# A change to a kernel

A Trainium2 kernel in raw Bass. Each change is traced through the code before it is run; then its result is given, and at the end why.

## The inputs

From the reference program:

~~~python
kernel_name = 'mk_adaln_d1_jaxref_r4_289a54'
~~~

The reference program's inputs, by name, type and shape:

~~~text
L0_attn_hidden_states: float32 [2, 2048, 512]
L0_attn_q_w: float32 [512, 512]
L0_attn_q_b: float32 [512]
L0_attn_k_w: float32 [512, 512]
L0_attn_k_b: float32 [512]
L0_attn_v_w: float32 [512, 512]
L0_attn_v_b: float32 [512]
L0_attn_o_w: float32 [512, 512]
L0_attn_o_b: float32 [512]
L0_ffn_lut: float32 [16]
L0_ffn_gate_idx: int32 [1376, 512]
L0_ffn_up_idx: int32 [1376, 512]
L0_ffn_down_idx: int32 [512, 1376]
L0_c: float32 [2, 512]
L0_wmod: float32 [512, 3072]
~~~

## The kernel

This version passes the check below. Parts that the changes do not touch are left out, as marked.

~~~python
from contextlib import ExitStack
import concourse.bass as bass
from concourse import mybir
ALU = mybir.AluOpType
ACT = mybir.ActivationFunctionType
AX = mybir.AxisListType
F32 = mybir.dt.float32
F16 = mybir.dt.float16
U32 = mybir.dt.uint32
I32 = mybir.dt.int32
RMAX = bass.bass_isa.ReduceOp.max
P = 128
BATCHES, SEQ, HID = 2, 2048, 512
HEADS = 16
HEAD = HID // HEADS
INTER = 1376
TABLE = 16
KC = HID // P
GROUP = 512
TILES = GROUP // P
GROUPS = BATCHES * SEQ // GROUP
PER_BATCH = SEQ // GROUP
FC = -(-INTER // P)
TAIL = INTER - (FC - 1) * P
OUTS = 2 * TILES + KC
LN_EPS = 1e-5
ATTN_EPS = 1e-6
# ... lines 28 to 35 stand in the diff
    ("pick", "r", "m1", "b", 5), ("pick", "c", "m1", "d", 7), ("leaf", "b", 4, None, 8), ("leaf", "d", 5, None, 9),
    ("pick", "r", "m2", "c", 9), ("pick", "b", "m1", "d", 11), ("leaf", "c", 6, None, 12), ("leaf", "d", 7, None, 13),
    ("bit", "m0", 8, None, 15), ("pick", "c", "m1", "d", 15), ("pick", "b", "m2", "c", 17),
# ... lines 39 to 41 left out
STEPS = len(LOOK_STEPS)
C_MAX, C_AMAX, C_POW, C_INV = 0, 8, 16, 24
S_K, S_V, S_Q, S_H1, S_H2, S_LUT, S_M0, S_M1 = range(8)
C_SPLIT, C_INV_K, C_INV_V, C_INV_Q, C_NEG_Q, C_INV_G, C_HID, C_INV_D, C_INV_O, C_TMP = 32, 33, 34, 35, 36, 37, 38, 39, 40, 42
def adaln_kernel(nc, x, qwT, qb, kwT, kb, vwT, vb, owT, ob, lut, gateT, upT, downT, cT, wmod, out):
    with ExitStack() as ctx:
        def sb(name, shape, dt):
            return ctx.enter_context(nc.sbuf_tensor(name, shape, dt))
        def sem(name):
            return ctx.enter_context(nc.semaphore(name))
        def part(arena, start, dt, *dims):
            n = 1
            for d in dims:
                n *= d
            words = n * (2 if dt == F16 else 4) // 4
            v = arena[:, start:start + words]
            if dt != U32:
                v = v.bitcast(dt)
            if len(dims) == 2:
                v = v.rearrange("p (a b) -> p a b", a=dims[0])
            elif len(dims) == 3:
                v = v.rearrange("p (a b c) -> p a b c", a=dims[0], b=dims[1])
            elif len(dims) == 4:
                v = v.rearrange("p (a b c d) -> p a b c d", a=dims[0], b=dims[1], c=dims[2])
            return v
        tile_w = KC * GROUP
        arena = sb("arena", [P, 4 * tile_w], U32)
        w_ffn = sb("w_ffn", [P, PIECES * GROUP], U32)
# ... lines 70 to 73 left out
        xn2 = part(arena, 2 * tile_w, F32, TILES, HID)
        ffn = w_ffn[:, :].bitcast(F16).rearrange("p (j w k n h) -> p j w k n h", j=FC, w=PARTS, k=KC, h=2)
        ffn_idx = w_ffn[:, :].bitcast(I32).rearrange("p (j w k n) -> p j w k n", j=FC, w=PARTS, k=KC)
        look_buf = sb("look_buf", [P, len(LOOK_BUFS), GROUP], U32)
# ... lines 78 to 85 stand in the diff
                     + [v[:, i * 2 * GROUP:(i + 1) * 2 * GROUP] for v in (arena, qn_words) for i in range(2)])
        owt = [qn_words.bitcast(F32).rearrange("p (k n) -> p k n", k=KC), part(look_flat, 0, F32, KC, HID)]
        hid_f = sb("hid_f", [P, 2, GROUP], F32)
        att_T = [hid_f[:, 0].rearrange("p (k n) -> p k n", k=KC), part(look_flat, tile_w, F32, KC, P)]
        m_tmp = [hid_f[:, 1], part(look_flat, tile_w + HID, F32, 1, HID)[:, 0]]
# ... lines 91 to 98 stand in the diff
        kp = part(shared, 2 * v_w, F32, 2, HID)
        k_t = part(shared, 2 * v_w + 2 * HID, F32, 1, HID)[:, 0]
        k_e = part(shared, 2 * v_w + 3 * HID, F32, 1, HID)[:, 0]
        q_e = part(shared, 2 * v_w + 4 * HID, F32, 1, HID)[:, 0]
# ... lines 103 to 110 left out
        vb_row = sb("vb_row", [P, HID], F32)
        obga = sb("obga", [P, BATCHES, HID], F32)
        ga_row = sb("ga_row", [P, BATCHES, HID], F32)
# ... lines 114 to 120 stand in the diff
        lut_f = part(look_flat, at + 48, F32, 1, TABLE)[:, 0]
        lut_s = part(look_flat, at + 64, F32, 1, TABLE)[:, 0]
        modm = sb("modm", [P, 4, KC, BATCHES], F32)
# ... lines 124 to 132 left out
        rstd = sb("rstd", [P, TILES], F32)
        nmr = sb("nmr", [P, TILES], F32)
        half = sb("half", [P, TILES], F32)
        bank = [ctx.enter_context(nc.psum_tensor(f"bank{i}", [P, HID], F32)) for i in range(8)]
        kv_bank = [bank[6 + i][:, 0:2 * (P + 1)].rearrange("p (k n) -> p k n", k=2) for i in range(2)]
        qp_dram = nc.dram_tensor("qp_dram", (GROUPS, P, KC * GROUP), F32, kind="Internal").ap()
        def sems(names):
            return (sem(n) for n in names.split())
        c_in, lut_in, rows_in, idx_first, idx_rest = sems("c_in lut_in rows_in idx_first idx_rest")
        raw_in = [sem(f"raw{n}_in") for n in "kvq"]
        mod_in = [sem(f"mod{m}_in") for m in range(6)]
# ... lines 144 to 151 stand in the diff
        stats_raw, stats_done, ve_done, rstd_done, nmr_done, xn_done = sems(
            "stats_raw stats_done ve_done rstd_done nmr_done xn_done")
        xT_done, h_f_done, h_done, proj_done = sems("xT_done h_f_done h_done proj_done")
        k_read, k_neg, k_pos, k_act, kp_done, v_read = sems("k_read k_neg k_pos k_act kp_done v_read")
        q_neg, q_read, q_act, qp_done, qp_out = sems("q_neg q_read q_act qp_done qp_out")
        kv_done, kv_read = sems("kv_done kv_read")
        look, looked = sems("look looked")
        waited = sem("waited")
        q0_in, q_in, qs_done, z_done, z_read, rec_done, qn_f_done, qn_hi_done, qn_done = sems(
            "q0_in q_in qs_done z_done z_read rec_done qn_f_done qn_hi_done qn_done")
        o_done, xob_done, x1_done, stats2_raw, stats2_done, ve2_done, rstd2_done, nmr2_done, xn2_done = sems(
            "o_done xob_done x1_done stats2_raw stats2_done ve2_done rstd2_done nmr2_done xn2_done")
        x2T_done, h2_f_done, h2_done = sems("x2T_done h2_f_done h2_done")
        gate_done, up_done, silu_g_done, hid_f_done, hid_hi_done, hid_done, down_done = sems(
            "gate_done up_done silu_g_done hid_f_done hid_hi_done hid_done down_done")
        y_read, y_done = sems("y_read y_done")
        stored = [sem("stored0"), sem("stored1")]
        block = ctx.enter_context(nc.Block())
        xv = x.rearrange("b (g t p) d -> (b g) p t d", t=TILES, p=P)
        ov = out.rearrange("b (g t p) d -> (b g) p t d", t=TILES, p=P)
        def chunked(w, k=KC):
            return w.rearrange("(k p) n -> p k n", k=k)
        def flat(v):
            return v.rearrange("p k n -> p (k n)")
        def c1(i):
            return sc[:, bass.ds(i, 1)]
# ... lines 178 to 181 left out
        def wait_apart(eng, s, n):
            eng.wait_ge(s, n)
            eng.sem_inc(waited, 1)
# ... lines 185 to 190 stand in the diff
        @block.sync
        def _(sp):
            primed(sp, ((qp_out, 16),))
            sp.dma_start(ct, chunked(cT)).then_inc(c_in, 16)
            sp.dma_start(lut_f, lut.partition_broadcast(P)).then_inc(lut_in, 16)
            def load_mod(m):
                sp.dma_start(mod_raw[m], chunked(wmod[:, m * HID:(m + 1) * HID])).then_inc(mod_in[m], 16)
            load_mod(1)
            load_mod(0)
# ... lines 200 to 214 stand in the diff
                    sp.dma_start(ffn_idx[:, j, w, :, 0:m], chunked(src[:, j * P:j * P + m])).then_inc(s, 16)
                sp.dma_start(ffn_idx[0:m, j, 2].rearrange("p k n -> p (k n)"), downT[j * P:j * P + m, :]).then_inc(s, 16)
            sp.wait_ge(w_split, 2)
# ... lines 218 to 226 stand in the diff
            def stage_a(g, par, load):
                if load:
                    sp.wait_ge(xT_done, 4 * g + 4)
# ... lines 230 to 238 stand in the diff
            sp.dma_start(xg[:, 0], xv[0]).then_inc(x_in[0], 16)
            stage_a(6, 0, False)
            sp.wait_ge(proj_done, OUTS * 7 + 2 * OUTS)
# ... lines 242 to 245 left out
            sp.dma_start(flat(qp[:]), qp_dram[1]).then_inc(q_in, 16)
            sp.wait_ge(x2T_done, 8)
            sp.dma_start(xg[:, 1], xv[1]).then_inc(x_in[1], 16)
            def stage_b(g, par, load):
                if load:
                    sp.wait_ge(qn_f_done, 4 * g + 8)
                    sp.dma_start(flat(qp[:]), qp_dram[g + 2]).then_inc(q_in, 16)
                sp.wait_ge(y_done, 4 * g + 8)
                sp.dma_start(ov[g], xg[:, par]).then_inc(stored[par], 16)
                if load:
                    sp.wait_ge(stored[par], 16 * (g // 2 + 1))
                    sp.dma_start(xg[:, par], xv[g + 2]).then_inc(x_in[par], 16)
            stage_b(0, 0, True)
            sp.wait_ge(looked, 4)
            sp.dma_start(owt[1], chunked(owT)).then_inc(ow_in[1], 16)
# ... lines 261 to 269 left out
        def _(pool):
# ... lines 271 to 273 left out
            def link(ins):
                step[0] += 1
                ins.then_inc(pool_step, 1)
                pool.wait_ge(pool_step, step[0])
# ... lines 278 to 286 left out
            def all_max(n, count):
                pool.wait_ge(maxed, count)
                pool.partition_all_reduce(c1(C_AMAX + n), c1(C_MAX + n), P, RMAX).then_inc(reduced, 1)
                pool.wait_ge(reduced, count)
            def norm(n, ready, s_ve, s_rstd, s_nmr):
                wait_apart(pool, ready, 4 * n + 4)
                pool.tensor_scalar(ve[:], mv[:, :, 1], 1.0, LN_EPS, ALU.mult, ALU.add).then_inc(s_ve, 1)
                pool.wait_ge(s_ve, n + 1)
                pool.tensor_tensor(rstd[:], ve[:], half[:], ALU.pow).then_inc(s_rstd, 1)
                wait_apart(pool, s_rstd, n + 1)
                pool.tensor_scalar(nmr[:], mv[:, :, 0], -1.0, 0.0, ALU.mult, ALU.add).then_inc(s_nmr, 1)
                pool.wait_ge(s_nmr, 2 * n + 3)
                pool.tensor_tensor(nmr[:], nmr[:], rstd[:], ALU.mult).then_inc(s_nmr, 1)
                wait_apart(pool, s_nmr, 2 * n + 4)
            def xn_a(n, par):
                norm(n, stats_done, ve_done, rstd_done, nmr_done)
                for t in range(TILES):
                    pool.tensor_scalar(xg[:, par, t], xg[:, par, t], rstd[:, t:t + 1], nmr[:, t:t + 1],
                                       ALU.mult, ALU.add).then_inc(xn_done, 1)
# ... lines 306 to 314 left out
            def stage_a(g, par, more, extra={}):
                for o in range(OUTS):
                    if o < 2 * TILES and o % 2 == 1:
                        kp_out(g, o // 2)
                    if more and o == 4:
                        xn_a(g + 1, 1 - par)
                    if o >= 2 * TILES:
                        qp_sum(g, o - 2 * TILES)
                    if more and 7 <= o < 11:
                        h_lo_a(g + 1, 1 - par, o - 7)
                    run(extra, o)
# ... lines 326 to 329 left out
            def xob(n, par):
                wait_apart(pool, x_in[par], 64 + 16 * (n // 2 + 1))
                wait_apart(pool, obga_ready, n // PER_BATCH + 1)
                for t in range(TILES):
                    pool.tensor_tensor(xg[:, par, t], xg[:, par, t], obga[:, n // PER_BATCH], ALU.add).then_inc(xob_done, 1)
            def xn_b(n, par, rows):
                norm(n, stats2_done, ve2_done, rstd2_done, nmr2_done)
                wait_apart(pool, x2T_done, 4 * n + 4)
                for t in range(TILES):
                    pool.tensor_scalar(rows[:, t], xg[:, par, t], rstd[:, t:t + 1], nmr[:, t:t + 1],
                                       ALU.mult, ALU.add).then_inc(xn2_done, 1)
            def h_lo_b(n, par, c):
# ... lines 342 to 366 stand in the diff
            xn_b(0, 0, xg[:, 1])
            for c in range(KC):
                h_lo_b(0, 0, c)
            def hid_lo(g, j):
                m, i = rows_of(j), j % 2
                pool.wait_ge(hid_hi_done, FC * g + j + 1)
                pool.tensor_tensor(hid[0:m, i, 1], hid_f[0:m, i], hid[0:m, i, 0], ALU.subtract).then_inc(hid_done, 1)
            def stage_b(g, par, more, extra={}):
                n, np = g + 1, 1 - par
                before = {1: [lambda: qn_lo(n, 0)], 2: [lambda: qn_lo(n, 1)], 3: [lambda: qn_lo(n, 2), lambda: xob(n, np)],
# ... lines 377 to 385 left out
                for t in range(TILES):
                    pool.wait_ge(y_read, 4 * g + t + 5)
                    pool.tensor_tensor(xg[:, par, t], xg[:, par, t], y_t[:, t % 2], ALU.add).then_inc(y_done, 1)
# ... lines 389 to 399 left out
        def _(act):
# ... lines 401 to 428 left out
            def q_acts(g, c):
# ... lines 430 to 433 left out
                src = bank[2 + c]
# ... lines 435 to 438 left out
            def stage_a(g, par, more, extra={}):
                for o in range(OUTS):
                    if o < 2 * TILES and o % 2 == 1:
                        k_acts(g, o // 2)
                        v_out(g, o // 2)
                    if o >= 2 * TILES:
                        q_acts(g, o - 2 * TILES)
                    if more and 6 <= o < 10:
                        h_a(g + 1, 1 - par, o - 6)
                    run(extra, o)
            def den(n, c):
# ... lines 450 to 452 left out
                act.activation(qn_f[:, c % 2], bank[c % 2][:], ACT.Copy, bias=ATTN_EPS / SEQ).then_inc(z_read, 1)
            def qn_hi(n, c):
# ... lines 455 to 457 left out
                act.activation(qn[:, 0, c], qn_f[:, c % 2], ACT.Copy).then_inc(qn_hi_done, 1)
            def h_b(n, par, c):
                b = n // PER_BATCH
                act.wait_ge(x2T_done, 4 * n + c + 5)
                act.wait_ge(h2_done, 4 * n + c + 3)
# ... lines 463 to 479 stand in the diff
                                  10: [lambda: qn_hi(0, 2)]})
            qn_hi(0, 3)
            for c in range(KC):
                h_b(0, 0, c)
            def silu_gate(g, j):
                m = rows_of(j)
                act.wait_ge(gate_done, FC * g + j + 1)
                act.wait_ge(hid_f_done, FC * g + FC + last_use(j))
                act.activation(silu_g[0:m, j % 2], bank[6][0:m], ACT.Silu, scale=c1(C_INV_G)[0:m]).then_inc(silu_g_done, 1)
            def hid_hi(g, j):
                m, i = rows_of(j), j % 2
                act.wait_ge(hid_f_done, FC * g + j + 1 + FC)
                act.wait_ge(down_done, FC * g + FC + last_use(j))
                act.activation(hid[0:m, i, 0], hid_f[0:m, i], ACT.Copy).then_inc(hid_hi_done, 1)
            def stage_b(g, par, more):
                n, np = g + 1, 1 - par
                before = {0: [lambda: den(n, 0)], 1: [lambda: qn_hi(n, 0), lambda: den(n, 1)],
# ... lines 497 to 508 left out
            with act.Fori(0, 2) as pair:
                for par in range(2):
                    stage_b(2 * pair + (2 + par), par, True)
            stage_b(6, 0, True)
# ... lines 513 to 519 stand in the diff
                ins.then_inc(dve_step, 1)
                dve.wait_ge(dve_step, step[0])
            def pow2(n):
# ... lines 523 to 525 left out
                link(dve.tensor_scalar(c1(C_INV + n).bitcast(U32), bits, EXPONENT, EXPONENT,
                                       ALU.bitwise_and, ALU.bitwise_xor))
            def absmax(src, n):
# ... lines 529 to 536 stand in the diff
                link(dve.tensor_scalar(flat(whi[:, i]), flat(raw[i]), c1(C_SPLIT), None, ALU.mult))
                dve.scalar_tensor_tensor(flat(wlo[:, i]), flat(raw[i]), c1(C_SPLIT), flat(whi[:, i]),
                                         ALU.mult, ALU.subtract).then_inc(w_split, 1)
                if n != S_K:
                    inverse(col, n)
            def inverse(col, n):
                link(dve.scalar_tensor_tensor(c1(col), c1(C_POW + S_H1), 2.0 ** -23, c1(C_POW + n), ALU.mult, ALU.mult))
            def mod_columns(s, n):
                src = bank[7 - s // 2][:, 0:2 * KC * BATCHES].rearrange("p (s k b) -> p s k b", s=2, k=KC)
                dve.tensor_scalar(mods[:, s], src[:, 0], 1.0, None, ALU.add)
                link(dve.tensor_scalar(mods[:, s + 1], src[:, 1], 1.0, 0.0, ALU.mult, ALU.add))
                absmax(mods[:, s:s + 2], n)
            def mod_scale(s, n):
                pow2(n)
                link(dve.tensor_scalar(c1(C_SPLIT), c1(C_INV + n), 2.0 ** 8, None, ALU.mult))
                link(dve.tensor_scalar(modm[:, s:s + 2].rearrange("p a b c -> p (a b c)"),
                                       mods[:, s:s + 2].rearrange("p a b c -> p (a b c)"), c1(C_SPLIT), None, ALU.mult))
            def stats_a(n, par):
                dve.wait_ge(x_in[par], 16 * (n // 2 + 1))
                dve.wait_ge(nmr_done, 2 * n + 2)
                for t in range(TILES):
                    dve.bn_stats(stats[:, t], xg[:, par, t]).then_inc(stats_raw, 1)
                for t in range(TILES):
                    wait_apart(dve, stats_raw, 4 * n + t + 1)
                    dve.bn_aggr(mv[:, t], stats[:, t]).then_inc(stats_done, 1)
            dve.wait_ge(lut_in, 16)
            absmax(lut_f, S_LUT)
            for b in range(BATCHES):
                dve.memset(kv[:, b].rearrange("p k n -> p (k n)"), 0.0).then_inc(dve_step, 1)
                step[0] += 1
            dve.wait_ge(silu_done, 1)
            for b in range(BATCHES):
                for k in range(KC):
                    dve.tensor_copy(silu_cr[:, k, b], silu_c[:, k, b:b + 1].to_broadcast([P, P])).then_inc(rep_done, 1)
            dve.wait_ge(reduced, 1)
            pow2(S_LUT)
            link(dve.tensor_scalar(c1(C_SPLIT), c1(C_INV + S_LUT), 2.0 ** 13, None, ALU.mult))
            link(dve.tensor_scalar(lut_s, lut_f, c1(C_SPLIT), None, ALU.mult))
            link(dve.tensor_copy(tab_h[:, :, 0], lut_s))
            link(dve.tensor_tensor(tab_h[:, :, 1], lut_s, tab_h[:, :, 0], ALU.subtract))
# ... lines 577 to 606 stand in the diff
                link(dve.tensor_scalar(size, row.bitcast(U32), MAGNITUDE, None, ALU.bitwise_and))
                link(dve.tensor_scalar(sign.bitcast(F32), sign.bitcast(F32), 2.0, -1.0, ALU.mult, ALU.add))
                link(dve.scalar_tensor_tensor(row, size.bitcast(F32), 0.25, sign.bitcast(F32), ALU.max, ALU.mult))
            def look_step(p, wide, i, done):
                kind, dst, a, b, need = LOOK_STEPS[i]
                words = w_ffn[:, bass.ds(p * GROUP, GROUP * (2 if wide else 1))]
                def buf(k):
                    k = LOOK_BUFS.index(k)
                    return look_wide[k] if wide else look_buf[:, k]
                if done + need:
                    dve.wait_ge(look, done + need)
                if kind == "bit":
                    ins = dve.tensor_scalar(buf(dst), words, a, None, ALU.bitwise_and)
                elif kind == "ones":
                    ins = dve.tensor_scalar(buf(dst).bitcast(I32), words.bitcast(I32), 31, 31,
                                            ALU.logical_shift_left, ALU.arith_shift_right)
                elif kind == "leaf":
                    ins = dve.tensor_scalar(buf(dst), buf("m0"), tab_x[:, a:a + 1], tab[:, 2 * a:2 * a + 1],
                                            ALU.bitwise_and, ALU.bitwise_xor)
                elif kind == "store":
                    ins = dve.tensor_copy(words, buf(a))
# ... lines 628 to 641 stand in the diff
                dve.scalar_tensor_tensor(k_t, bank[2 + 2 * t % 4][:], c1(C_INV_K), kb_row[:],
                                         ALU.mult, ALU.add).then_inc(k_read, 1)
            def kv_sum(g):
                dve.wait_ge(kv_done, 4 * g + 8)
                for i in range(2):
# ... lines 647 to 653 stand in the diff
                    run(extra, (o, 0))
                    if o < 2 * TILES and o % 2 == 0:
                        k_out(g, o // 2)
# ... lines 657 to 664 stand in the diff
                link(dve.reciprocal(krec[:], krec[:]))
                for c in range(KC):
                    a = kv[:, b, c, 0:P]
                    link(dve.scalar_tensor_tensor(a, a, krec[:, c:c + 1], vb_row[:, c * P:(c + 1) * P], ALU.mult, ALU.add))
                    link(dve.tensor_tensor(a, a, same_head[:], ALU.mult))
                dve.sem_inc(att_done, 1)
            def m_attT(b):
                dve.wait_ge(attT_done, b + 1)
                dve.tensor_copy(att_T[b], bank[0][:].rearrange("p (k n) -> p k n", k=KC)).then_inc(attT_read, 1)
            def m_out(b, c):
                dve.wait_ge(m_done, b * KC + c + 1)
                dve.tensor_tensor(m_full[:, b * KC + c], bank[(c + 1) % 2][:], ga_row[:, b], ALU.mult).then_inc(m_read, 1)
# ... lines 677 to 679 left out
            def m_scale(b):
                dve.wait_ge(reduced, 7 + b)
# ... lines 682 to 689 left out
            def o_bias(b):
                link(dve.tensor_tensor(obga[:, b], obga[:, b], ga_row[:, b], ALU.mult))
                dve.sem_inc(obga_ready, 1)
            def qs_all(n, q, s, count):
                dve.wait_ge(s, count)
                for c in range(KC):
                    dve.tensor_scalar(q[:, c], q[:, c], ksq[:, n // PER_BATCH, c:c + 1], None, ALU.mult).then_inc(qs_done, 1)
            def qn_full(n, q, c):
# ... lines 698 to 701 left out
                dve.scalar_tensor_tensor(qn_f[:, c % 2], q[:, c], 2.0 ** 15, qn_f[:, c % 2],
                                         ALU.mult, ALU.mult).then_inc(qn_f_done, 1)
            def x1_tile(n, par, t):
# ... lines 705 to 707 left out
                dve.scalar_tensor_tensor(xg[:, par, t], bank[t % 2][:], c1(C_INV_O + n // PER_BATCH), xg[:, par, t],
                                         ALU.mult, ALU.add).then_inc(x1_done, 1)
                dve.wait_ge(x1_done, k)
                if t == 0:
                    dve.wait_ge(nmr2_done, 2 * n + 2)
                dve.bn_stats(stats[:, t], xg[:, par, t]).then_inc(stats2_raw, 1)
# ... lines 714 to 733 stand in the diff
                3: [lambda: m_cut(0, 2)], 4: [lambda: m_cut(0, 3), lambda: dve.sem_inc(m_ready, 1)],
                5: [lambda: qn_full(0, q0, 0)], 6: [lambda: clamp(ga_row[:, 1])], 7: [lambda: qn_full(0, q0, 1)],
                8: [lambda: o_bias(1), lambda: clamp(gb_row[:, 0])], 10: [lambda: clamp(gb_row[:, 1])], 9: [lambda: qn_full(0, q0, 2)]})
# ... lines 737 to 739 left out
            def hid_full(g, j):
# ... lines 741 to 743 left out
                dve.wait_ge(up_done, k + 2 * FC)
                dve.wait_ge(hid_done, FC * g + FC + last_use(j))
                dve.scalar_tensor_tensor(hid_f[0:m, i], bank[7][0:m], c1(C_HID)[0:m], silu_g[0:m, i],
                                         ALU.mult, ALU.mult).then_inc(hid_f_done, 1)
            def y_tile(g, t):
                k = 4 * g + t + 1
                dve.wait_ge(y_done, k + 2)
                dve.scalar_tensor_tensor(y_t[:, t % 2], bank[2 + t][:], c1(C_INV_D), gb_row[:, g // PER_BATCH],
                                         ALU.mult, ALU.mult).then_inc(y_read, 1)
            def stage_b(g, par, more, load, looks=False, extra={}, early={}):
                n, np = g + 1, 1 - par
                before = {5: [lambda: x1_tile(n, np, 1)], 6: [lambda: x1_tile(n, np, 3)]}
                after = {0: [lambda: qn_full(n, qp, 0)], 1: [lambda: qn_full(n, qp, 1)], 2: [lambda: qn_full(n, qp, 2)],
                         3: [lambda: qn_full(n, qp, 3)], 4: [lambda: x1_tile(n, np, 0)], 5: [lambda: x1_tile(n, np, 2)]}
                for j in range(FC):
# ... lines 759 to 762 left out
                    if more:
                        run(after, j)
                    run(extra, j)
# ... lines 766 to 772 stand in the diff
                        if j == FC - 2:
                            dve.wait_ge(look, LOOK_B0 * STEPS)
                            dve.sem_inc(looked, 1)
                dve.wait_ge(down_done, FC * g + 2 * FC)
# ... lines 777 to 780 left out
            stage_b(1, 1, True, True, extra={
                2: [lambda: m_att(1)], 6: [lambda: m_attT(1)], 7: [lambda: m_out(1, 2), lambda: m_out(1, 3), lambda: m_max(1)],
                8: [lambda: m_scale(1)], 9: [lambda: m_cut(1, 0), lambda: m_cut(1, 1)],
                10: [lambda: m_cut(1, 2), lambda: m_cut(1, 3), lambda: dve.sem_inc(m_ready, 1)]},
# ... lines 785 to 791 left out
        def _(pe):
            primed(pe, ((proj_done, 2 * OUTS), (kv_done, 4), (o_done, 4), (x2T_done, 4), (up_done, 2 * FC), (down_done, FC)))
            def three(dst, pairs, start=True, stop=True):
                last = None
                for i, ((a_hi, a_lo), (b_hi, b_lo)) in enumerate(pairs):
                    first, end = start and i == 0, stop and i == len(pairs) - 1
                    pe.matmul(dst, a_hi, b_hi, start=first, stop=False)
                    pe.matmul(dst, a_hi, b_lo, start=False, stop=False)
                    last = pe.matmul(dst, a_lo, b_hi, start=False, stop=end)
                return last
            def turn(src, c, done):
                for t in range(TILES):
                    last = pe.transpose(bank[c % 2][:, t * P:(t + 1) * P], src[:, t, c * P:(c + 1) * P], ident[:])
# ... lines 805 to 810 left out
            def out_a(g, par, o):
# ... lines 812 to 828 left out
                three(bank[2 + o % 4][:], pairs).then_inc(proj_done, 1)
            def kv_a(g, t):
                pe.wait_ge(kp_done, 4 * g + t + 5)
                pe.wait_ge(v_read, 4 * g + t + 1)
                if t == 0:
                    pe.wait_ge(kv_read, 2 * g + 2)
                for c in range(KC):
                    n = P + 1
                    at = (c % 2) * n
# ... lines 838 to 846 stand in the diff
                        if late and o == 7:
                            pe.wait_ge(m_read, KC)
                        xT_a(g + 1, 1 - par, o - late - 6)
                    run(extra, o)
            def m_turn(b):
                pe.wait_ge(att_done, b + 1)
                if b == 0:
                    pe.wait_ge(h_f_done, 4 * 6 + 3 + 4)
                else:
                    pe.wait_ge(x1_done, 4 * 2 + 3)
                for c in range(KC):
                    last = pe.transpose(bank[0][:, c * P:(c + 1) * P], kv[:, b, c, 0:P], ident[:])
                last.then_inc(attT_done, 1)
            def m_prod(b, c):
                if c == 0:
                    pe.wait_ge(ow_in[b], 16)
                    pe.wait_ge(attT_read, b + 1)
                    if b == 0:
                        pe.wait_ge(h_f_done, 4 * 6 + 4 + 4)
# ... lines 866 to 870 left out
            def z_piece(n, q, c):
# ... lines 872 to 876 left out
                pe.matmul(bank[c % 2][:], same_head[:], q[:, c], start=True, stop=True).then_inc(z_done, 1)
            def o_piece(n, t):
# ... lines 879 to 888 left out
                three(bank[t % 2][:], pairs).then_inc(o_done, 1)
            def t_piece(n, rows, c):
# ... lines 891 to 896 left out
                turn(rows, c, x2T_done)
            def columns(slot, s):
                pe.wait_ge(mod_in[s], 16)
# ... lines 900 to 916 stand in the diff
            pe.wait_ge(pool_step, 3 + P // HEAD)
# ... lines 918 to 935 stand in the diff
                                  3: [lambda: z_piece(0, q0, 0)], 4: [lambda: z_piece(0, q0, 1)],
                                  6: [lambda: z_piece(0, q0, 2)], 8: [lambda: z_piece(0, q0, 3)]})
            for t in range(TILES):
# ... lines 939 to 946 left out
            def gate(g, par, j):
                if j == 0:
                    pe.wait_ge(h2_done, 4 * g + 8)
                pe.wait_ge(silu_g_done, FC * g + j + 1)
                gate_up(g, par, j, 0, bank[6]).then_inc(gate_done, 1)
            def up(g, par, j):
                pe.wait_ge(hid_f_done, FC * g + FC + j)
                gate_up(g, par, j, 1, bank[7]).then_inc(up_done, 1)
            def down(g, j):
                m, i = rows_of(j), j % 2
                pe.wait_ge(hid_done, FC * g + j + 1 + FC)
# ... lines 958 to 960 left out
                for t in range(TILES):
                    pairs = [((hid[0:m, i, 0, t * P:(t + 1) * P], hid[0:m, i, 1, t * P:(t + 1) * P]),
                              (w_down[0:m, :, 0], w_down[0:m, :, 1]))]
                    last = three(bank[2 + t][:], pairs, start=(j == 0), stop=(j == FC - 1))
# ... lines 965 to 1003 left out
def kernel(**inputs):
# ... lines 1005 to 1012 left out
    laid = dict(
        x=a("L0_attn_hidden_states"),
        qwT=t("L0_attn_q_w"), qb=np.ascontiguousarray(a("L0_attn_q_b").reshape(KC, P).T), kwT=t("L0_attn_k_w"), kb=a("L0_attn_k_b"),
# ... lines 1016 to 1029 left out
~~~

## The check

Each version is built for the chip and then run in the instruction-level simulator with its race detector on. The run must end, and the outputs must be finite and agree with the reference within bounds. A version can fail by a data race, a semaphore race, a deadlock, NaN or inf, wrong values, a read of memory that it has not written, or a refusal by the build. The simulator fills memory that was never written with NaN and refuses most reads of bytes that still belong to an earlier tile. The race detector takes semaphore waits and drains, with what follows from them, as order. Queue order serves between TensorE's matmuls and transposes, except in the row-tile case below; on another engine it does not order a compute instruction's write after an earlier compute instruction's read, whatever the distance. It also counts as data races, when nothing orders them, two engines on one PSUM bank and 32-partition quadrant, reads included; two matmuls from different row tiles of one tiling mode into one bank and quadrant; and two Pool instructions in which different Q7 cores both read or both write the same 16 partitions, the cores being counted from each operand's start partition. A wait on an engine's compute instruction covers its earlier compute instructions. Most reads of SBUF or PSUM bytes last written under another tensor's name are refused, padding included.

## Change 1, to the kernel above

~~~diff
--- before.py
+++ after.py
@@ -28,8 +28,8 @@
 EXPONENT, MAGNITUDE = 0x7F800000, 0x7FFFFFFF
 PARTS = 3
 PIECES = FC * PARTS
-LOOK_A, LOOK_A6 = 4, 3
-LOOK_B0 = PIECES - 6 * LOOK_A - LOOK_A6
+LOOK_0, LOOK_PAIR, LOOK_5, LOOK_6 = 6, 7, 4, 3
+LOOK_B0 = PIECES - LOOK_0 - 2 * LOOK_PAIR - LOOK_5 - LOOK_6
 LOOK_STEPS = [
     ("bit", "m1", 2, None, 0), ("bit", "m2", 4, None, 0), ("ones", "m0", None, None, 0),
     ("leaf", "b", 1, None, 3), ("leaf", "r", 0, None, 3), ("leaf", "c", 2, None, 3), ("leaf", "d", 3, None, 3),
@@ -78,8 +78,6 @@
         look_flat = look_buf[:, :, :].rearrange("p a b -> p (a b)")
         raw = [part(w_ffn, i * tile_w, F32, KC, HID) for i in range(3)]
         mod_raw = {m: part(w_ffn, (3 + i) * tile_w, F32, KC, HID) for i, m in enumerate((1, 0, 2, 5, 4))}
-        mod_raw[3] = part(look_flat, 0, F32, KC, HID)
-        silu_cr = part(arena, 0, F32, KC, BATCHES, P)
         qn = sb("qn", [P, 2, KC, GROUP], F16)
         qn_words = qn[:, :, :, :].rearrange("p a b c -> p (a b c)").bitcast(U32)
         look_wide = ([look_flat[:, i * 2 * GROUP:(i + 1) * 2 * GROUP] for i in range(3)]
@@ -91,8 +89,10 @@
         xg = sb("xg", [P, 2, TILES, HID], F32)
         h = sb("h", [P, 2, 2, KC, GROUP], F16)
         q0 = h[:, 0].rearrange("p a b c -> p (a b c)").bitcast(F32).rearrange("p (k n) -> p k n", k=KC)
+        silu_cr = hid_f[:, :, :].rearrange("p i (k m) -> p (i k) m", k=KC).rearrange("p (k b) m -> p k b m", k=KC)
         h_f = sb("h_f", [P, 2, GROUP], F32)
         qp = sb("qp", [P, KC, GROUP], F32)
+        mod_raw[3] = qp[:, :, :]
         shared = sb("shared", [P, 2 * KC * (P + 1) + 5 * GROUP], U32)
         v_w = KC * (P + 1)
         v_one = part(shared, 0, F32, 2, KC, P + 1)
@@ -114,7 +114,7 @@
         gb_row = sb("gb_row", [P, BATCHES, HID], F32)
         qb_col = sb("qb_col", [P, KC], F32)
         qb_neg = sb("qb_neg", [P, KC], F32)
-        at = tile_w
+        at = 3 * 2 * GROUP
         ct = part(look_flat, at, F32, KC, BATCHES)
         silu_c = part(look_flat, at + 8, F32, KC, BATCHES)
         mods = part(look_flat, at + 16, F32, 4, KC, BATCHES)
@@ -144,8 +144,8 @@
         ow_in = [sem("ow0_in"), sem("ow1_in")]
         consts, silu_done, rep_done, cols_done, rows_done, rows_read = sems(
             "consts silu_done rep_done cols_done rows_done rows_read")
-        maxed, reduced, dve_step, pool_step, h1_ready, v_ready, q_ready, obga_ready, w_split = sems(
-            "maxed reduced dve_step pool_step h1_ready v_ready q_ready obga_ready w_split")
+        maxed, reduced, dve_step, pool_step, h1_ready, q_ready, obga_ready, w_split = sems(
+            "maxed reduced dve_step pool_step h1_ready q_ready obga_ready w_split")
         att_done, attT_done, attT_read, m_done, m_read, m_ready = sems(
             "att_done attT_done attT_read m_done m_read m_ready")
         x_in = [sem("x_in0"), sem("x_in1")]
@@ -185,6 +185,7 @@
         def run(extra, at):
             for piece in extra.get(at, ()):
                 piece()
+        ROW_BANK, COL_BANK = (2, 3, 0, 1), (7, 0)
         def primed(eng, pairs):
             for s, n in pairs:
                 eng.sem_inc(s, n)
@@ -200,15 +201,15 @@
             sp.dma_start(xg[:, 0], xv[0]).then_inc(x_in[0], 16)
             sp.dma_start(raw[0], chunked(kwT)).then_inc(raw_in[0], 16)
             load_mod(2)
-            load_mod(5)
             sp.dma_start(raw[1], chunked(vwT)).then_inc(raw_in[1], 16)
             for row, src in ((kb_row[:], kb), (vb_row[:], vb), (obga[:, 0], ob), (obga[:, 1], ob)):
                 sp.dma_start(row, src.partition_broadcast(P)).then_inc(rows_in, 16)
             sp.dma_start(qb_col[:], qb).then_inc(rows_in, 16)
+            sp.dma_start(raw[2], chunked(qwT)).then_inc(raw_in[2], 16)
+            load_mod(5)
+            sp.dma_start(xg[:, 1], xv[1]).then_inc(x_in[1], 16)
             load_mod(4)
             load_mod(3)
-            sp.dma_start(raw[2], chunked(qwT)).then_inc(raw_in[2], 16)
-            sp.dma_start(xg[:, 1], xv[1]).then_inc(x_in[1], 16)
             def load_indices(j, s):
                 m = rows_of(j)
                 for w, src in ((0, gateT), (1, upT)):
@@ -218,9 +219,11 @@
             load_indices(0, idx_first)
             load_indices(1, idx_first)
             sp.wait_ge(w_split, 3)
+            for j in (2, 3):
+                load_indices(j, idx_rest)
             sp.wait_ge(rows_done, 4)
             sp.wait_ge(cols_done, 2)
-            for j in range(2, FC):
+            for j in range(4, FC):
                 if j == FC - 1:
                     sp.wait_ge(consts, 2)
                 load_indices(j, idx_rest)
@@ -230,9 +233,11 @@
                     sp.dma_start(xg[:, par], xv[g + 2]).then_inc(x_in[par], 16)
                 sp.wait_ge(qp_done, 4 * g + 8)
                 sp.dma_start(qp_dram[g], flat(qp[:])).then_inc(qp_out, 16)
-            with sp.Fori(0, 3) as pair:
-                for par in range(2):
-                    stage_a(2 * pair + par, par, True)
+            stage_a(0, 0, True)
+            with sp.Fori(0, 2) as pair:
+                for par in (1, 0):
+                    stage_a(2 * pair + (2 - par), par, True)
+            stage_a(5, 1, True)
             sp.wait_ge(looked, 1)
             sp.dma_start(owt[0], chunked(owT)).then_inc(ow_in[0], 16)
             sp.wait_ge(xT_done, 4 * 6 + 4)
@@ -342,25 +347,30 @@
                 pool.wait_ge(h2_f_done, 4 * n + c + 5)
                 pool.tensor_tensor(h[:, par, 1, c], h_f[:, c % 2], h[:, par, 0, c], ALU.subtract).then_inc(h2_done, 1)
             all_max(S_LUT, 1)
-            xn_a(0, 0)
-            pool.wait_ge(xn_done, 4)
+            norm(0, stats_done, ve_done, rstd_done, nmr_done)
             all_max(S_K, 2)
             all_max(S_H1, 3)
+            all_max(S_V, 4)
             for c in range(KC):
                 h_lo_a(0, 0, c)
             pool.wait_ge(h_done, 8)
-            all_max(S_V, 4)
-            all_max(S_H2, 5)
-            all_max(S_Q, 6)
-            pool.wait_ge(cols_done, 2)
-            pool.memset(w_ffn[:, (FC - 1) * PARTS * GROUP:PIECES * GROUP], 0).then_inc(consts, 1)
-            with pool.Fori(0, 3) as pair:
-                for par in range(2):
-                    stage_a(2 * pair + par, par, True)
+            all_max(S_Q, 5)
+            def h2_max():
+                pool.wait_ge(xn_done, 4 * 1 + 4)
+                all_max(S_H2, 6)
+            def clear_tail():
+                pool.wait_ge(cols_done, 2)
+                pool.memset(w_ffn[:, (FC - 1) * PARTS * GROUP:PIECES * GROUP], 0).then_inc(consts, 1)
+            stage_a(0, 0, True, {5: [h2_max, clear_tail]})
+            with pool.Fori(0, 2) as pair:
+                for par in (1, 0):
+                    stage_a(2 * pair + (2 - par), par, True)
+            stage_a(5, 1, True)
             def m0_max():
-                pool.wait_ge(kp_done, 4 * 6 + 8)
+                pool.wait_ge(h_done, 4 * 7 + 8)
+                pool.wait_ge(qp_done, 4 * 6 + 8)
                 all_max(S_M0, 7)
-            stage_a(6, 0, True, {7: [m0_max]})
+            stage_a(6, 0, True, {11: [m0_max]})
             stage_a(7, 1, False, {2: [lambda: xob(0, 0)], 6: [lambda: qn_lo(0, 0)], 8: [lambda: qn_lo(0, 1)],
                                   10: [lambda: qn_lo(0, 2)]})
             qn_lo(0, 3)
@@ -463,17 +473,24 @@
                 if c == 0:
                     act.wait_ge(up_done, FC * n + FC)
                 h_chunk(par, c, h2_f_done, modm[:, 2, c, bass.ds(b, 1)], modm[:, 3, c, bass.ds(b, 1)])
+            def row_out(i):
+                act.wait_ge(rows_done, i + 1)
+                act.activation((ga_row, gb_row)[i // 2][:, i % 2], bank[ROW_BANK[i]][:], ACT.Copy).then_inc(rows_read, 1)
+            act.wait_ge(nmr_done, 4)
+            for t in range(TILES):
+                act.activation(xg[:, 0, t], xg[:, 0, t], ACT.Identity, bias=nmr[:, t:t + 1],
+                               scale=rstd[:, t:t + 1]).then_inc(xn_done, 1)
             act.wait_ge(h1_ready, 1)
             for c in range(KC):
                 h_a(0, 0, c)
-            for i in range(4):
-                act.wait_ge(rows_done, i + 1)
-                act.activation((ga_row, gb_row)[i // 2][:, i % 2], bank[2 + i][:], ACT.Copy).then_inc(rows_read, 1)
-            act.wait_ge(v_ready, 1)
+            row_out(0)
+            row_out(1)
             act.wait_ge(q_ready, 1)
-            with act.Fori(0, 3) as pair:
-                for par in range(2):
-                    stage_a(2 * pair + par, par, True)
+            stage_a(0, 0, True, {2: [lambda: row_out(2)], 3: [lambda: row_out(3)]})
+            with act.Fori(0, 2) as pair:
+                for par in (1, 0):
+                    stage_a(2 * pair + (2 - par), par, True)
+            stage_a(5, 1, True)
             stage_a(6, 0, True)
             stage_a(7, 1, False, {4: [lambda: den(0, 0)], 5: [lambda: den(0, 1)], 6: [lambda: qn_hi(0, 0)],
                                   7: [lambda: den(0, 2)], 8: [lambda: qn_hi(0, 1)], 9: [lambda: den(0, 3)],
@@ -513,7 +530,7 @@
             stage_b(7, 1, False)
         @block.vector
         def _(dve):
-            primed(dve, ((kv_read, 2), (look, LOOK_A // 2 * STEPS), (hid_f_done, FC), (y_read, 4)))
+            primed(dve, ((kv_read, 2), (look, STEPS), (hid_f_done, FC), (y_read, 4)))
             step = [0]
             def link(ins):
                 step[0] += 1
@@ -529,8 +546,6 @@
                 axis = {1: AX.X, 2: AX.XY, 3: AX.XYZ}[len(src.shape) - 1]
                 dve.tensor_reduce(c1(C_MAX + n), src, axis, ALU.max, apply_absolute_value=True).then_inc(maxed, 1)
             def weight(i, n, count, col):
-                dve.wait_ge(raw_in[i], 16)
-                absmax(raw[i], n)
                 dve.wait_ge(reduced, count)
                 pow2(n)
                 link(dve.tensor_scalar(c1(C_SPLIT), c1(C_INV + n), 2.0 ** 13, None, ALU.mult))
@@ -577,30 +592,37 @@
             pairs = tab[:, :].rearrange("p (j b) -> p j b", b=2)
             link(dve.tensor_tensor(tab_x[:], pairs[:, :, 0], pairs[:, :, 1], ALU.bitwise_xor))
             stats_a(0, 0)
-            weight(0, S_K, 2, C_INV_K)
+            dve.wait_ge(raw_in[0], 16)
+            absmax(raw[0], S_K)
             dve.wait_ge(cols_done, 1)
             mod_columns(0, S_H1)
+            weight(0, S_K, 2, C_INV_K)
             dve.wait_ge(reduced, 3)
             mod_scale(0, S_H1)
             inverse(C_INV_K, S_K)
             dve.sem_inc(h1_ready, 1)
+            dve.wait_ge(raw_in[1], 16)
+            absmax(raw[1], S_V)
             weight(1, S_V, 4, C_INV_V)
-            dve.sem_inc(v_ready, 1)
-            dve.wait_ge(cols_done, 2)
-            mod_columns(2, S_H2)
-            dve.wait_ge(reduced, 5)
-            mod_scale(2, S_H2)
-            weight(2, S_Q, 6, C_INV_Q)
+            dve.wait_ge(raw_in[2], 16)
+            absmax(raw[2], S_Q)
+            weight(2, S_Q, 5, C_INV_Q)
             link(dve.tensor_scalar(c1(C_NEG_Q), c1(C_INV_Q), -1.0, None, ALU.mult))
             dve.wait_ge(rows_in, 5 * 16)
             link(dve.tensor_scalar(qb_neg[:], qb_col[:], -1.0, None, ALU.mult))
-            e_l, e_h, r_l, r_h = c1(C_POW + S_LUT), c1(C_POW + S_H2), c1(C_INV + S_LUT), c1(C_INV + S_H2)
-            link(dve.scalar_tensor_tensor(c1(C_INV_G), e_l, 2.0 ** -23, e_h, ALU.mult, ALU.mult))
-            link(dve.scalar_tensor_tensor(c1(C_HID), r_l, 2.0 ** -34, r_h, ALU.mult, ALU.mult))
-            link(dve.tensor_tensor(c1(C_TMP), e_l, e_h, ALU.mult))
-            link(dve.tensor_tensor(c1(C_TMP + 1), c1(C_TMP), c1(C_TMP), ALU.mult))
-            link(dve.scalar_tensor_tensor(c1(C_INV_D), c1(C_TMP + 1), 2.0 ** -5, e_l, ALU.mult, ALU.mult))
             dve.sem_inc(q_ready, 1)
+            def h2_columns():
+                dve.wait_ge(cols_done, 2)
+                mod_columns(2, S_H2)
+            def h2_scales():
+                dve.wait_ge(reduced, 6)
+                mod_scale(2, S_H2)
+                e_l, e_h, r_l, r_h = c1(C_POW + S_LUT), c1(C_POW + S_H2), c1(C_INV + S_LUT), c1(C_INV + S_H2)
+                link(dve.scalar_tensor_tensor(c1(C_INV_G), e_l, 2.0 ** -23, e_h, ALU.mult, ALU.mult))
+                link(dve.scalar_tensor_tensor(c1(C_HID), r_l, 2.0 ** -34, r_h, ALU.mult, ALU.mult))
+                link(dve.tensor_tensor(c1(C_TMP), e_l, e_h, ALU.mult))
+                link(dve.tensor_tensor(c1(C_TMP + 1), c1(C_TMP), c1(C_TMP), ALU.mult))
+                link(dve.scalar_tensor_tensor(c1(C_INV_D), c1(C_TMP + 1), 2.0 ** -5, e_l, ALU.mult, ALU.mult))
             def clamp(row):
                 sign, size = hid_f[:, 0].bitcast(U32), hid_f[:, 1].bitcast(U32)
                 link(dve.tensor_scalar(sign.bitcast(F32), row, 0.0, None, ALU.is_ge))
@@ -628,14 +650,16 @@
                 else:
                     ins = dve.copy_predicated(buf(dst), buf(a), buf(b))
                 ins.then_inc(look, 1)
-            def lookup(first, pieces, wide, before, share, shares):
-                step_pieces = 2 if wide else 1
-                total = pieces // step_pieces * STEPS
+            def in_twos(first, pieces):
+                return [(first + p, p + 1 < pieces) for p in range(0, pieces, 2)]
+            def lookup(units, before, share, shares):
+                total = len(units) * STEPS
                 if share == 0:
                     dve.wait_ge(look, before)
                     dve.sem_clear(look)
                 for i in range(total * share // shares, total * (share + 1) // shares):
-                    look_step(first + i // STEPS * step_pieces, wide, i % STEPS, i // STEPS * STEPS)
+                    p, wide = units[i // STEPS]
+                    look_step(p, wide, i % STEPS, i // STEPS * STEPS)
             def k_out(g, t):
                 dve.wait_ge(proj_done, OUTS * g + 2 * t + 1 + 2 * OUTS)
                 dve.wait_ge(k_pos, 4 * g + t + 4)
@@ -647,7 +671,7 @@
                     acc = kv[:, g // PER_BATCH, 2 * i:2 * i + 2]
                     dve.wait_ge(kv_read, 2 * g + i + 1)
                     dve.tensor_tensor(acc, acc, kv_bank[i], ALU.add).then_inc(kv_read, 1)
-            def stage_a(g, par, more, pieces=0, wide=False, before=0, first=0, extra={}):
+            def stage_a(g, par, more, look=None, extra={}):
                 if more:
                     stats_a(g + 1, 1 - par)
                 for o in range(OUTS):
@@ -657,8 +681,9 @@
                     run(extra, o)
                     if o == OUTS - 1:
                         kv_sum(g)
-                    if pieces:
-                        lookup(first, pieces, wide, before, o, OUTS)
+                    if look:
+                        units, before, share, shares = look
+                        lookup(units, before, share + o, shares)
             def m_att(b):
                 link(dve.tensor_scalar(ksq[:, b], kv[:, b, :, P], 1.0 / SEQ, None, ALU.mult))
                 link(dve.tensor_scalar(krec[:], kv[:, b, :, P], 1e-30, None, ALU.max))
@@ -714,20 +739,25 @@
                 wait_apart(dve, stats2_raw, k)
                 dve.bn_aggr(mv[:, t], stats[:, t]).then_inc(stats2_done, 1)
             dve.wait_ge(idx_first, 6 * 16)
-            with dve.Fori(0, 3) as pair:
-                for par in range(2):
-                    g = 2 * pair + par
-                    if par:
-                        dve.wait_ge(idx_rest, (FC - 2) * 3 * 16)
-                    stage_a(g, par, True, LOOK_A, True, LOOK_A // 2 * STEPS, LOOK_A * g)
-            dve.wait_ge(look, LOOK_A // 2 * STEPS)
+            pair_steps = -(-LOOK_PAIR // 2) * STEPS
+            stage_a(0, 0, True, (in_twos(0, LOOK_0), STEPS, 0, OUTS), {7: [h2_columns], 8: [h2_scales]})
+            dve.wait_ge(look, LOOK_0 // 2 * STEPS)
+            dve.sem_inc(look, pair_steps - LOOK_0 // 2 * STEPS)
+            dve.wait_ge(idx_rest, (FC - 2) * 3 * 16)
+            with dve.Fori(0, 2) as pair:
+                units = in_twos(LOOK_PAIR * pair + LOOK_0, LOOK_PAIR)
+                for par in (1, 0):
+                    stage_a(2 * pair + (2 - par), par, True, (units, pair_steps, (1 - par) * OUTS, 2 * OUTS))
+            stage_a(5, 1, True, (in_twos(LOOK_0 + 2 * LOOK_PAIR, LOOK_5), pair_steps, 0, OUTS))
+            dve.wait_ge(look, LOOK_5 // 2 * STEPS)
             dve.sem_inc(looked, 1)
             dve.wait_ge(rows_read, 4)
-            stage_a(6, 0, True, LOOK_A6, False, LOOK_A // 2 * STEPS, LOOK_A * 6,
+            stage_a(6, 0, True, ([(LOOK_0 + 2 * LOOK_PAIR + LOOK_5 + p, False) for p in range(LOOK_6)],
+                                 LOOK_5 // 2 * STEPS, 0, OUTS),
                     {(0, 0): [lambda: m_att(0)], 1: [lambda: clamp(ga_row[:, 0])], 2: [lambda: m_attT(0)],
                      4: [lambda: m_out(0, 0)], 5: [lambda: m_out(0, 1)],
                      6: [lambda: m_out(0, 2)], 7: [lambda: m_out(0, 3)], 8: [lambda: m_max(0), lambda: o_bias(0)]})
-            dve.wait_ge(look, LOOK_A6 * STEPS)
+            dve.wait_ge(look, LOOK_6 * STEPS)
             dve.sem_inc(looked, 1)
             stage_a(7, 1, False, extra={
                 0: [lambda: m_scale(0), lambda: m_cut(0, 0)], 1: [lambda: m_cut(0, 1)], 2: [lambda: qs_all(0, q0, q0_in, 16)],
@@ -766,7 +796,7 @@
                     if load and j == FC - 2:
                         qs_all(n + 1, qp, q_in, 16 * (n + 1))
                     if looks and j < FC - 1:
-                        lookup(PIECES - LOOK_B0, LOOK_B0, False, LOOK_A6 * STEPS, j, FC - 1)
+                        lookup([(PIECES - LOOK_B0 + p, False) for p in range(LOOK_B0)], LOOK_6 * STEPS, j, FC - 1)
                         if j == 5:
                             dve.wait_ge(look, LOOK_B0 // 2 * STEPS)
                             dve.sem_inc(looked, 1)
@@ -838,9 +868,13 @@
                     last = pe.matmul(bank[6 + c // 2][:, at:at + n], kp[:, t % 2, c * P:(c + 1) * P], v_one[:, t % 2, c],
                                      start=(t == 0 and c % 2 == 0), stop=(t == TILES - 1), skip_group_check=True)
                 last.then_inc(kv_done, 1)
-            def stage_a(g, par, more, extra={}, late=False):
+            def stage_a(g, par, more, extra={}, late=False, first=False):
                 for o in range(OUTS):
+                    if first and o in (0, 1, 2 * TILES):
+                        pe.wait_ge(w_split, min(o + 1, 3))
                     out_a(g, par, o)
+                    if first and o == 3:
+                        pe.wait_ge(reduced, 3)
                     if o in (3, 5, 7, 9):
                         kv_a(g, (o - 3) // 2)
                     if more and 6 <= o - late < 10:
@@ -900,17 +934,16 @@
                 for c in range(KC):
                     at = (slot % 2 * KC + c) * BATCHES
                     for k in range(KC):
-                        last = pe.matmul(bank[7 - slot // 2][:, at:at + BATCHES], mod_raw[s][:, k, c * P:(c + 1) * P], silu_c[:, k],
+                        last = pe.matmul(bank[COL_BANK[slot // 2]][:, at:at + BATCHES], mod_raw[s][:, k, c * P:(c + 1) * P], silu_c[:, k],
                                          start=(k == 0), stop=(k == KC - 1), skip_group_check=True)
                 if slot % 2:
                     last.then_inc(cols_done, 1)
-            def rows(i, s):
+            def row(i, s):
                 pe.wait_ge(mod_in[s], 16)
-                for b in range(BATCHES):
-                    for k in range(KC):
-                        last = pe.matmul(bank[2 + 2 * i + b][:], silu_cr[:, k, b], mod_raw[s][:, k],
-                                         start=(k == 0), stop=(k == KC - 1))
-                    last.then_inc(rows_done, 1)
+                for k in range(KC):
+                    last = pe.matmul(bank[ROW_BANK[i]][:], silu_cr[:, k, i % 2], mod_raw[s][:, k],
+                                     start=(k == 0), stop=(k == KC - 1))
+                last.then_inc(rows_done, 1)
             pe.wait_ge(silu_done, 1)
             columns(0, 1)
             columns(1, 0)
@@ -918,18 +951,23 @@
             xT_a(0, 0, 0)
             xT_a(0, 0, 1)
             pe.wait_ge(rep_done, BATCHES * KC)
-            rows(0, 2)
+            row(0, 2)
+            row(1, 2)
             xT_a(0, 0, 2)
             xT_a(0, 0, 3)
-            rows(1, 5)
-            columns(2, 4)
-            columns(3, 3)
-            pe.wait_ge(rows_read, 4)
-            pe.wait_ge(w_split, 3)
-            pe.wait_ge(reduced, 5)
-            with pe.Fori(0, 3) as pair:
-                for par in range(2):
-                    stage_a(2 * pair + par, par, True)
+            pe.wait_ge(rows_read, 2)
+            def row_b(b):
+                pe.wait_ge(h_f_done, 4 + 3 + b)
+                row(2 + b, 5)
+            def columns_b():
+                pe.wait_ge(rows_read, 3)
+                columns(2, 4)
+            stage_a(0, 0, True, {0: [lambda: row_b(0)], 1: [lambda: row_b(1)], 2: [columns_b], 3: [lambda: columns(3, 3)],
+                                 5: [lambda: pe.wait_ge(reduced, 6), lambda: pe.wait_ge(rows_read, 4)]}, first=True)
+            with pe.Fori(0, 2) as pair:
+                for par in (1, 0):
+                    stage_a(2 * pair + (2 - par), par, True)
+            stage_a(5, 1, True)
             stage_a(6, 0, True, {1: [lambda: m_turn(0)], 3: [lambda: m_prod(0, 0)], 4: [lambda: m_prod(0, 1)],
                                  5: [lambda: m_prod(0, 2)], 6: [lambda: m_prod(0, 3)]}, late=True)
             stage_a(7, 1, False, {2: [lambda: pe.wait_ge(h_f_done, 4 * 8 + 4)],
~~~

### Trace

1. The diff, hunk by hunk.
 - Constants: LOOK_0=6, LOOK_PAIR=7, LOOK_5=4, LOOK_6=3.
 - `silu_cr` moves from `arena` to `hid_f`, `mod_raw[3]` from `look_flat` to `qp`, and `at` becomes 3072.
 - `v_ready` is removed. `ROW_BANK=(2,3,0,1)` and `COL_BANK=(7,0)` are new.
 - SP: new load order, indices for j=2,3 sooner, stages 0 and 5 peeled.
 - Pool: `norm` alone for group 0, new reduction order, `h2_max` and `clear_tail` at o=5 of stage 0, `m0_max` at o=11 of stage 6.
 - ACT: applies xn for group 0; rows 2 and 3 are copied in stage 0.
 - DVE: `look` primed with STEPS, absmax hoisted out of `weight`, `h2_columns` at o=7 and `h2_scales` at o=8, lookup takes units.
 - PE: `columns` and `row` use new banks; stage 0 carries rows, columns and waits.

2. Moved buffers. `silu_cr` needs 4·2·128=1024 words and `hid_f` holds 2·512=1024. The rearranges give [P,8,128], then [P,4,2,128]. DVE writes it before `rep_done` 8, for which PE waits. The first printed reuse is `clamp` in stage 6, after `rows_read` 4, which follows `rows_done` 4. This closes.
`mod_raw[3]` is [P,4,512] in `qp`. PE reads it at o=3, while `qp_sum` starts at o=8; the lines of the q path are left out, but its projection is issued by PE after those columns.

3. Do wide lookup buffers hit the small constants? The wide buffers in `look_flat` cover words 0..3071, and the constants begin at 3072. Stage 0 uses only wide units (0,2,4). A narrow unit can reach the seventh buffer, but narrow units begin in the Fori, after `h2_scales`. This closes.

4. Index loads. One j takes 3·4·128=1536 words. j=0,1 fill 0..3071, over raw[0] and part of raw[1], after `w_split` 2. j=2,3 fill 3072..6143, after `w_split` 3. j≥4 lies over the `mod_raw` area and waits for `rows_done` 4 and `cols_done` 2. This closes for the weight areas.

5. The `look` counts. Stage 0 waits for STEPS, clears, and adds 3·STEPS. The explicit increment adds STEPS, giving pair_steps=4·STEPS. Each Fori trip does 3 wide units and 1 narrow, 4·STEPS over 24 shares: pieces 6..12, then 13..19. Stage 5 does 20..23 with 2·STEPS and stage 6 does 24..26 with 3·STEPS. LOOK_B0=33-6-14-4-3=6. Does a narrow unit overwrite a wide buffer still being read? Its first step has need 0, and `dve.wait_ge(look, done + need)` waits for every step of the earlier units. This closes.

6. Reductions before stage 0. `maxed` rises in the order LUT, K, H1, V, Q, that is 1..5, and Pool reduces in that order. `weight(0)` waits for 2, `mod_scale(0)` for 3, `weight(1)` for 4 and `weight(2)` for 5. Is `C_SPLIT` rewritten while the last op of `weight` reads it? The linked ops of `pow2` come between, and their waits cover the earlier DVE instruction. This closes.

7. ACT's xn for group 0. `act.wait_ge(nmr_done, 4)` matches `wait_apart(pool, s_nmr, 2 * n + 4)` with n=0. Pool's next `norm` comes at o=4 of stage 0, after its `h_lo_a(0, ...)` calls and `pool.wait_ge(h_done, 8)`; those need ACT's h chunks, issued after its xn instructions. This closes.

8. PE rows in stage 0. `row_b(0)` waits `h_f_done` 7 and writes bank 0, `row_b(1)` waits 8 and writes bank 1. The passing `m_turn` form `4 * 6 + 3 + 4` shows an offset of 4, so 7 means chunk 2 of group 0. `columns_b` at o=2 waits `rows_read` 3. ACT gives that at its o=2, for which its o=1 work needs only projections 0 and 1. PE's `rows_read` 4 at o=5 comes from ACT's o=3, needing projections up to 3. No cycle here.

9. Who raises `reduced` to 6? PE's stage 0 has `5: [lambda: pe.wait_ge(reduced, 6), ...]`.
 - Pool: `all_max(S_H2, 6)` first does `pool.wait_ge(maxed, 6)`.
 - DVE: the sixth `maxed` increment is the absmax in `mod_columns(2, S_H2)`, called only by `h2_columns`, at key 7.
 - No other reduction is left to fill the count: the five before stage 0 are listed in step 6, and the seventh, S_M0, belongs to stage 6.

10. Can DVE reach key 7 while PE stands at key 5? In DVE `stage_a` the loop goes `run(extra, (o, 0))`, `k_out` on even o<8, then `run(extra, o)`. At o=6 `k_out(0, 3)` does `dve.wait_ge(proj_done, OUTS * g + 2 * t + 1 + 2 * OUTS)`, which is 0+6+1+24=31.
 - PE primes `proj_done` with 24, and `three(bank[2 + o % 4][:], pairs).then_inc(proj_done, 1)` adds one per output.
 - After o=0..5 the value is 30. PE's loop runs `run(extra, o)` at the end of o=5, before `out_a(0, 0, 6)`.
 - So PE waits for `reduced` 6, Pool for `maxed` 6, DVE for `proj_done` 31, and PE for itself. Does the count allow one output of slack? SP's wait `proj_done, OUTS * 7 + 2 * OUTS` after stage 6 confirms 12 per stage and a prime of 24. There is no slack. The cycle closes on every schedule.

11. Does the H2 data arrive where it is read? `columns(2, 4)` and `columns(3, 3)` write `bank[COL_BANK[1]]`, which is bank 0. The unchanged `mod_columns` reads `bank[7 - s // 2]`, for s=2 bank 6, into which `kv_a` accumulates. This is a second fault: wrong source, and a possible bank conflict with PE. It sits inside `h2_columns`, which step 10 shows is never reached.

12. Remaining places. `m0_max` at o=11 of stage 6 is served by DVE's `m_max(0)` at key 8. DVE's next need of `reduced` 7 is `m_scale(0)` in stage 7, after stage 6 on Pool. SP stalled on `rows_done` and `cols_done` does not hold stage 0, since xg[:, 1] is issued earlier. No printed line gives an earlier race.

13. Weighing. The four-link wait of step 10 is certain and comes in stage 0 between outputs 5 and 6. The bank mismatch of step 11 lies behind it. The forecast is that the run stops with PE, Pool and DVE waiting on each other, and the other engines stalled behind them.

Verdict before the run: it deadlocks (chance of passing: 2 in 100).

### Result

The version deadlocked.

~~~text
DeadlockException: Deadlock detected!
simulate(): machine quiescent with 6 timeline(s) still parked — deadlock:
  Core 0: PE waits for PL, PL waits for DVE, DVE waits for PE.
  The program has branches, so an instruction said to be still to come may never run.
  Core 0: PE is stuck at I-5253 (EventSemaphore, just before kernel.py:828): reduced (Sem123) is 5 and must be >= 6. PL I-361 (PartitionAllReduce, kernel.py:294) would add 1, but PL is stuck at it; 2 more instructions would add to it.
  Core 0: PL is stuck at I-361 (PartitionAllReduce, kernel.py:294): maxed (Sem122) is 5 and must be >= 6. DVE I-2992 (TensorReduce, kernel.py:547) would add 1, but comes 9 instructions after I-2976, where DVE is stuck; 2 more instructions would add to it.
  Core 0: DVE is stuck at I-2976 (EventSemaphore, just before kernel.py:666): proj_done (Sem147) is 30 and must be >= 31. PE I-5265 (Matmult, kernel.py:830) would add 1, but comes 12 instructions after I-5253, where PE is stuck; 65 more instructions would add to it.
  Core 0: ACT is stuck at I-1292 (EventSemaphore, just before kernel.py:416): xT_done (Sem144) is 4 and must be >= 5. PE I-5271 (Matmult, kernel.py:834) would add 1, but comes 17 instructions after I-5253, where PE is stuck; 19 more instructions would add to it.
  Core 0: SP is stuck at I-106 (DMACopy, kernel.py:216): consts (Sem116) is 1 and must be >= 2. PL I-364 (Memset, kernel.py:363) would add 1, but comes 2 instructions after I-361, where PL is stuck.
~~~

## Trying a fix

Step 10 holds: `reduced` 5 of 6, `maxed` 5 of 6 and `proj_done` 30 of 31 are its three waits. `h2_columns` must run before DVE's `k_out(0, 3)`, since PE's wait guards bank 0 for `xT_a`. Step 11's bank 6 read needs `COL_BANK` too.

~~~diff
--- before.py
+++ after.py
@@ -558,5 +558,5 @@
                 link(dve.scalar_tensor_tensor(c1(col), c1(C_POW + S_H1), 2.0 ** -23, c1(C_POW + n), ALU.mult, ALU.mult))
             def mod_columns(s, n):
-                src = bank[7 - s // 2][:, 0:2 * KC * BATCHES].rearrange("p (s k b) -> p s k b", s=2, k=KC)
+                src = bank[COL_BANK[s // 2]][:, 0:2 * KC * BATCHES].rearrange("p (s k b) -> p s k b", s=2, k=KC)
                 dve.tensor_scalar(mods[:, s], src[:, 0], 1.0, None, ALU.add)
                 link(dve.tensor_scalar(mods[:, s + 1], src[:, 1], 1.0, 0.0, ALU.mult, ALU.add))
@@ -741,5 +741,5 @@
             dve.wait_ge(idx_first, 6 * 16)
             pair_steps = -(-LOOK_PAIR // 2) * STEPS
-            stage_a(0, 0, True, (in_twos(0, LOOK_0), STEPS, 0, OUTS), {7: [h2_columns], 8: [h2_scales]})
+            stage_a(0, 0, True, (in_twos(0, LOOK_0), STEPS, 0, OUTS), {5: [h2_columns], 8: [h2_scales]})
             dve.wait_ge(look, LOOK_0 // 2 * STEPS)
             dve.sem_inc(look, pair_steps - LOOK_0 // 2 * STEPS)
~~~

At key 5 DVE has needed `proj_done` 29 only, and PE issued both column sets by key 3. The sixth `maxed` then lets Pool raise `reduced` to 6, and PE enters output 6 after DVE has read bank 0. All counts stay as they are. The remaining risk is a second fault in the later stages that the deadlock hid, above all in left-out users of `hid_f`, `qp` or the arena; the printed orders there close. Chance of passing: 77 in 100.

The patched version passed the check.

The run confirms that the two edits together pass; the patched version was not run on a chip. Neither edit was tested alone, so the bank correction rests on the printed columns and reader. The patch cures the cycle without adding a wait or giving up part of the change. The "must" said of `h2_columns` before `k_out(0, 3)` is too strict: by the printed lines PE's wait on `reduced` 6 could instead stand between `out_a(0, 0, 6)` and `xT_a`, the call that rewrites bank 0, with `h2_columns` left at key 7. That placement was not run.

## Why change 1 failed

The rule comes from the code: a `wait_ge` needs an increment that does not itself depend on that wait. Before the change PE waited for the H2 reduction ahead of its stage loop, and DVE read those columns ahead of its own, so no projection stood between them.

A second rule concerns the bank: a reader must index the bank that its producer writes.

A chip would hang too (not run). The Trainium skill's page on debugging hangs lists unsatisfiable semaphore waits as a cause.

The trace in hindsight. A count in step 13 is wrong: it calls the wait four-link, while the cycle has three links, PE to Pool to DVE to PE. Steps 9 and 10 decided the case and hold. Step 12 treats SP as possibly held on `rows_done` and `cols_done`. The message shows it parked later, on `consts`, because `clear_tail` follows `h2_max` on Pool; the conclusion about SP stands.

The second fault, of step 11, was never reached in the failing run. The patched version reads `bank[COL_BANK[s // 2]]`. What the wrong bank would have reported is not run.

Steps 2 and 8 lean partly on left-out q-path and ACT lines.

To carry over. When set-up work moves into a pipelined stage at numbered slots, follow each new wait through every engine to its increment, and check that the producer's slot needs no output the waiting engine issues after that wait. When a bank choice becomes a table, also check the reader's index formula.
